# A change to a kernel

A Trainium2 kernel in Tile. Each change is traced through the code before it is run; then its result is given, and at the end why.

## The inputs

From the reference program:

~~~python
kernel_name = 'mk_gps_d2_gnn_r8_799b79'
~~~

The reference program's inputs, by name, type and shape:

~~~text
x: float32 [1250, 1024]
src: int32 [21250]
dst: int32 [21250]
L0_gnn_W: float32 [1024, 1024]
L0_gnn_b: float32 [1024]
L0_mix_Wq: float32 [1024, 1024]
L0_mix_bq: float32 [1024]
L0_mix_Wk: float32 [1024, 1024]
L0_mix_bk: float32 [1024]
L0_mix_Wv: float32 [1024, 1024]
L0_mix_bv: float32 [1024]
L0_mix_Wo: float32 [1024, 1024]
L0_mix_bo: float32 [1024]
L0_mix_projection: float32 [16, 256, 64]
L0_ffn_router_gate: float32 [1024, 8]
L0_ffn_gate_w: float32 [8, 1024, 512]
L0_ffn_up_w: float32 [8, 1024, 512]
L0_ffn_down_w: float32 [8, 512, 1024]
L1_gnn_W_self0: float32 [1024, 1024]
L1_gnn_W_neigh0: float32 [1024, 1024]
L1_gnn_b0: float32 [1024]
L1_gnn_W_self1: float32 [1024, 1024]
L1_gnn_W_neigh1: float32 [1024, 1024]
L1_gnn_b1: float32 [1024]
L1_mix_Wq: float32 [1024, 1024]
L1_mix_bq: float32 [1024]
L1_mix_Wk: float32 [1024, 1024]
L1_mix_bk: float32 [1024]
L1_mix_Wv: float32 [1024, 1024]
L1_mix_bv: float32 [1024]
L1_mix_Wo: float32 [1024, 1024]
L1_mix_bo: float32 [1024]
L1_mix_P: float32 [16, 64, 64]
L1_ffn_w12: float32 [8, 512, 1024]
L1_ffn_w3: float32 [8, 1024, 256]
L1_ffn_gate_w: float32 [8, 1024]
~~~

## The kernel

This version passes the check below. Parts that the changes do not touch are left out, as marked.

~~~python
from contextlib import ExitStack
from itertools import islice
from types import SimpleNamespace
import concourse.bass as bass
import concourse.tile as tile
from concourse import mybir
from concourse.masks import make_identity
from concourse._compat import with_exitstack
F32 = mybir.dt.float32
F32R = mybir.dt.float32r
F16 = mybir.dt.float16
BF16 = mybir.dt.bfloat16
I32 = mybir.dt.int32
U32 = mybir.dt.uint32
AF = mybir.ActivationFunctionType
OP = mybir.AluOpType
AX = mybir.AxisListType
PSUM = bass.MemoryType.PSUM
DRAM = bass.MemoryType.DRAM
P = 128
N = 1250
D = 1024
KB = D // P
T = 10
TS = [min(P, N - P * t) for t in range(T)]
TOK = [slice(P * t, P * t + TS[t]) for t in range(T)]
CHUNKS = [(0, 418), (418, 416), (834, 416)]
GROUPS = [(0, 4), (4, 8), (8, 10)]
NE = 21250
EC = NE // P
EB = 8
ADJ_D = P * 12210
HEADS = 16
F0 = 256
E = 8
I0 = 512
H1 = 256
CAP = 391
SLOTS = 392
WIDTHS = [248, 296, 344, SLOTS]
B = 32
NI = 13
NG = 4
ROWS = NI * B
WAVES = [(0, 4), (4, 8), (8, 10)]
BLOCKS = 10
UC = 4
NU = 12
COLS = NU * UC
WIDTHS1 = [128, 192, 256, 320, 384, 448, 512]
COUNTS = [P * (c + 1) for c in range(UC)]
LN_EPS = 1e-5
EXACT = 4096.0
@with_exitstack
def tile_gps(ctx: ExitStack, tc: tile.TileContext, a: dict, out: bass.AP):
    nc = tc.nc
    const = ctx.enter_context(tc.tile_pool(name="const", bufs=1))
    e = SimpleNamespace(
        wpool=ctx.enter_context(tc.tile_pool(name="weights", bufs=3)),
        small=ctx.enter_context(tc.tile_pool(name="small", bufs=3)),
        psum=ctx.enter_context(tc.tile_pool(name="psum", bufs=8, space=PSUM)))
    dram = ctx.enter_context(tc.tile_pool(name="dram", bufs=1, space=DRAM))
    ctx.enter_context(nc.allow_low_precision(reason="0/1 matrices are exact in bf16, edge counts in float32r"))
    e.ident = const.tile([P, P], F32, name="ident")
    make_identity(nc, e.ident)
    e.eps_t = const.tile([P, 1], F32, name="eps_t")
    nc.vector.memset(e.eps_t, LN_EPS)
    e.iota8 = const.tile([P, T, E], F32, name="iota8")
    nc.gpsimd.iota(e.iota8, pattern=[[0, T], [1, E]], base=0, channel_multiplier=0,
                   allow_small_or_imprecise_dtypes=True)
    e.ones_r = const.tile([P, P], F32R, name="ones_r")
    nc.vector.tensor_scalar(e.ones_r, e.ident, 0.0, 1.0, op0=OP.mult, op1=OP.add)
    e.ones = e.ones_r.bitcast(F32)
    e.dinv = const.tile([P, T], F32, name="dinv")
    e.minv = const.tile([P, T], F32, name="minv")
    e.many = const.tile([1, 1], I32, name="many")
    e.x1n_d = dram.tile([N + 1, D], F32, name="x1n_d")
    e.y_d = dram.tile([E * ROWS + 1, D], F32, name="y_d")
    e.slot_of = const.tile([P, T, 2], I32, name="slot_of")
    e.wts = const.tile([P, T, 2], F32, name="wts")
    e.adj_d = [dram.tile([ADJ_D, 1], F32, name=f"adj{i}_d") for i in range(2)]
    e.key_d = dram.tile([EC + 1, P], F32, name="key_d")
    e.x3n_d = dram.tile([N, D], F32, name="x3n_d")
    e.res_d = [dram.tile([N, D], F32, name=f"res{i}_d") for i in range(4)]
# ... lines 85 to 88 left out
def network(tc: tile.TileContext, a: dict, out: bass.AP, env: SimpleNamespace, exact: bool):
# ... lines 90 to 94 left out
    AGG = F32 if exact else F32R
    turn = [0]
    def evac(dst, src):
        turn[0] += 1
        if turn[0] % 2:
            nc.scalar.copy(dst, src)
        else:
            nc.vector.tensor_copy(dst, src)
    def bank(name):
        return psum.tile([P, 512], F32, name=name, tag="bank")
    def load_w(src, c0, name, rows=D, queue=None):
        w = wpool.tile([P, rows // P, 512], F32, name=name, tag="w")
        (queue or nc.sync).dma_start(w, src[:, c0:c0 + 512].rearrange("(k p) f -> p k f", p=P))
        return w
    def bcast(pool, src, c0, n, name, **kw):
        b = pool.tile([P, n], F32, name=name, **kw)
        nc.sync.dma_start(b, bass.AP(tensor=src.tensor, offset=src.offset + c0, ap=[[0, P], [1, n]]))
        return b
    def layernorm(dst, x, ts, last_on_act=False):
        st = small.tile([P, 2, 6], F32, name="st")
        for j in range(2):
            nc.vector.bn_stats(st[:ts, j, :], x[:, j * 512:(j + 1) * 512])
        mv = small.tile([P, 2], F32, name="mv")
        nc.vector.bn_aggr(mv[:ts], st[:ts].rearrange("p a b -> p (a b)"))
        sd = small.tile([P, 1], F32, name="sd")
        nc.scalar.activation(sd[:ts], mv[:ts, 1:2], AF.Sqrt, bias=eps_t[:ts])
        rs = small.tile([P, 1], F32, name="rs")
        nc.vector.reciprocal(rs[:ts], sd[:ts])
        if last_on_act:
            mm = small.tile([P, 1], F32, name="mm")
# ... lines 125 to 128 left out
    def transpose_rows(dst, src, t, nblk):
        ts = TS[t]
        for b0 in range(0, nblk, 4):
            pt = bank("pt")
            for b in range(4):
                nc.tensor.transpose(pt[:, b * P:b * P + ts], src[:, (b0 + b) * P:(b0 + b + 1) * P], ident[:ts, :ts])
            evac(dst[:, b0:b0 + 4, TOK[t]], pt.rearrange("p (b q) -> p b q", b=4)[:, :, :ts])
    def rows_of(xT, t, w, name, nk=KB, cols=512):
        pr = bank(name)
        for k in range(nk):
            nc.tensor.matmul(pr[:TS[t], :cols], xT[:, k, TOK[t]], w[:, k, :], start=(k == 0), stop=(k == nk - 1))
        return pr
    def parts_of(pool, shape, name):
        return [pool.tile(shape, AGG, name=name + half) for half in (("",) if exact else ("_hi", "_lo"))]
    def split(parts, src, scale=None):
        if scale is None:
            nc.scalar.copy(parts[0], src)
        else:
            nc.scalar.activation(parts[0], src, AF.Copy, scale=scale)
        if not exact:
            if scale is None:
                nc.vector.tensor_sub(parts[1], src, parts[0].bitcast(F32))
            else:
                nc.vector.scalar_tensor_tensor(parts[1], src, scale, parts[0].bitcast(F32), op0=OP.mult,
                                               op1=OP.subtract)
    def residual(pool, i, t, cols, bias):
        xr = pool.tile([P, 512], F32, name="xr", bufs=3)
        nc.sync.dma_start(xr[:TS[t]], (a["x"] if i is None else env.res_d[i])[TOK[t], cols])
        nc.gpsimd.tensor_add(xr[:TS[t]], xr[:TS[t]], bias[:TS[t]])
        return xr
    def by_width(n, widths, work):
        if len(widths) == 1:
            return work(widths[0])
        m = len(widths) // 2
        with tc.If(n <= widths[m - 1]) as cmp:
            by_width(n, widths[:m], work)
        with cmp.Else():
            by_width(n, widths[m:], work)
    s_x0 = ExitStack()
    xT = s_x0.enter_context(tc.tile_pool(name="x0T", bufs=1)).tile([P, KB, N], F32, name="x0T")
    w0 = load_w(a["L0_mix_Wk"], 0, "wk", queue=nc.scalar), load_w(a["L0_mix_Wv"], 0, "wv", queue=nc.scalar)
    def first_rows(lnp, t):
        ts = TS[t]
        xt = lnp.tile([P, D], F32, name="xt")
        nc.sync.dma_start(xt[:ts], a["x"][TOK[t], :])
        xn = lnp.tile([P, D], F32, name="xn")
        layernorm(xn[:ts], xt[:ts], ts)
        transpose_rows(xT, xn[:ts], t, KB)
    def edge_keys(edp, ew, enp):
        ezero = enp.tile([P, 407], F32, name="ezero")
        nc.gpsimd.memset(ezero, 0.0)
        for i in range(2):
            nc.sync.dma_start(adj_d[i].rearrange("(p r c) o -> p r (c o)", p=P, c=407),
                              ezero.unsqueeze(1).to_broadcast([P, 30, 407]))
        ends = []
        for j, name in enumerate(("src", "dst")):
            ei = enp.tile([P, EC + 1], I32, name=name + "_i")
            if j == 0:
                nc.gpsimd.memset(ei[:, EC:EC + 1], N)
            else:
                nc.gpsimd.iota(ei[:, EC:EC + 1], pattern=[[0, 1]], base=0, channel_multiplier=1)
            nc.sync.dma_start(ei[:, 0:EC], a[name][0:EC * P].rearrange("(p c) -> p c", p=P))
            nc.sync.dma_start(ei[0:NE - EC * P, EC:EC + 1], a[name][EC * P:NE].rearrange("(p c) -> p c", c=1))
            ef = enp.tile([P, EC + 1], F32, name=name + "_f")
            nc.vector.tensor_copy(ef, ei)
            ends.append(ef)
        key = edp.tile([P, EC + 1], F32, name="key")
        nc.vector.scalar_tensor_tensor(key, ends[0], float(N), ends[1], op0=OP.mult, op1=OP.add)
        for c0 in range(0, EC + 1, P):
# ... lines 198 to 200 left out
            kt = ew.tile([P, P], F32, name="keyT")
# ... lines 202 to 204 left out
    def edge_blocks(edp, ew, key):
        spare = edp.tile([P, 1], F32, name="spare")
        nc.gpsimd.iota(spare, pattern=[[0, 1]], base=N * N, channel_multiplier=1, allow_small_or_imprecise_dtypes=True)
        weight = edp.tile([P, P], F32, name="weight")
# ... lines 209 to 211 left out
        cnt = edp.tile([P, EC + 1], F32, name="cnt")
        dup = edp.tile([P, EC + 1], F32, name="dup")
        cell = edp.tile([P, EC + 1], I32, name="cell")
        for b0 in range(0, EC + 1, EB):
            n = min(EB, EC + 1 - b0)
            bs = slice(b0, b0 + n)
            row = ew.tile([P, EB, P], F32, name="keyrow")
            nc.sync.dma_start(row[:, :n, :].rearrange("p c q -> p (c q)"),
                              bass.AP(tensor=key_d.tensor, offset=key_d.offset + b0 * P, ap=[[0, P], [1, n * P]]))
            for c in range(n):
                e = b0 + c
                eq = ew.tile([P, P], BF16, name="eq")
# ... lines 224 to 226 left out
            off = ew.tile([P, EB], F32, name="off")[:, :n]
# ... lines 228 to 236 left out
    def normalized_heads(pool, w, b, dstT, before=lambda t: None):
        ready = None
        for t in range(T):
# ... lines 240 to 244 left out
            q = pool.tile([P, 512], F32, name="q")
            ready = q
            nc.vector.tensor_add(q[:ts], pr[:ts], b[:ts])
            sq = pool.tile([P, 512], F32, name="sq")
            nc.scalar.activation(sq[:ts], q[:ts], AF.Square)
            nr = small.tile([P, 8], F32, name="nr")
# ... lines 251 to 253 left out
            rn = small.tile([P, 8], F32, name="rn")
# ... lines 255 to 259 left out
    with tc.tile_pool(name="edges", bufs=1, side="right") as edp, \
            tc.tile_pool(name="mix0", bufs=1, side="right") as mp, \
            tc.tile_pool(name="mix0w", bufs=2, side="right") as mw:
        projT = mp.tile([P, HEADS // 2, F0], F32, name="projT")
        nc.scalar.dma_start(projT, a["L0_mix_projection"])
        kv = mp.tile([P, HEADS, 2, 65], F32, name="kv")
        with tc.tile_pool(name="mix0k", bufs=1, side="right") as kp, ExitStack() as s_edges:
            blocks = iter(())
            for half in range(2):
# ... lines 269 to 272 left out
                knT = kp.tile([P, 4, N], F32, name="knT")
                v = kp.tile([P, T, 8, 65], F32, name="v")
                nc.gpsimd.memset(v[:, :, :, 64:65], 1.0)
                if half == 0:
                    with tc.tile_pool(name="ln0", bufs=2) as lnp:
# ... lines 278 to 288 left out
                def key_features(pair, j):
# ... lines 290 to 296 left out
                    for hh in range(2):
                        kf = kfs[2 * pair + hh, j] = kp.tile([P, 2, F0], F32, name=f"kf{hh}", bufs=6 + 2 * hh)
# ... lines 299 to 320 left out
                if half == 0 and not exact:
                    ew = s_edges.enter_context(tc.tile_pool(name="edgew", bufs=2))
                    with tc.tile_pool(name="ends", bufs=1) as enp:
                        blocks = edge_blocks(edp, ew, edge_keys(edp, ew, enp))
        attnT = s_at0.enter_context(tc.tile_pool(name="attn0T", bufs=1)).tile([P, KB, N], F32, name="attn0T")
        with tc.tile_pool(name="mix0q", bufs=1, side="right") as qp:
            for half in range(2):
                wq = load_w(a["L0_mix_Wq"], half * 512, "wq")
                bq = bcast(mw, a["L0_mix_bq"], half * 512, 512, "bqk")
                qnT = qp.tile([P, 4, N], F32, name="qnT")
# ... lines 331 to 333 left out
                def features(u):
# ... lines 335 to 337 left out
                    qf = feats[u] = qp.tile([P, 2, 2, 512], F32, name="qf", bufs=2)
# ... lines 339 to 346 left out
                def attend(u):
# ... lines 348 to 351 left out
                    if g == 0:
                        ats[pair] = qp.tile([P, T, P], F32, name="at", bufs=2)
                    at = ats[pair]
                    for hh in range(2):
# ... lines 356 to 361 left out
                        for i0, i1 in ([(0, 4)] if n == 512 else [(0, 1), (1, 2)]):
                            ts = TS[t0 + i0]
                            den = small.tile([P, 4], F32, name="den")
# ... lines 365 to 368 left out
                def turned(pair):
                    at = ats.pop(pair)
                    for t0, t1 in GROUPS:
                        pt = bank("pat")
                        for i, t in enumerate(range(t0, t1)):
                            nc.tensor.transpose(pt[:, i * P:i * P + TS[t]], at[:TS[t], t, :], ident[:TS[t], :TS[t]])
                        n = sum(TS[t0:t1])
                        nc.scalar.copy(attnT[:, half * 4 + pair, t0 * P:t0 * P + n], pt[:, :n])
# ... lines 377 to 387 left out
    adj = s_adj.enter_context(tc.tile_pool(name="adj", bufs=1, side="right")).tile([P, T, N], AGG, name="adj")
    with tc.tile_pool(name="wo0", bufs=1) as bp:
        tables = [d[0:N * N, :].rearrange("(s d) o -> s (d o)", d=N) for d in adj_d]
        most = bp.tile([P, T], F32, name="most")
        nc.vector.memset(most, 0.0)
        for s in range(T):
            for c0 in (0, N // 2):
                cols = slice(c0, c0 + N // 2)
                two = []
                for i in range(2):
                    two.append(bp.tile([P, N // 2], F32, name=f"table{i}", bufs=2))
# ... lines 399 to 410 left out
        if not exact:
            most1 = bp.tile([P, 1], F32, name="most1")
# ... lines 413 to 418 left out
    if not exact:
        with tc.tile_pool(name="deg", bufs=1) as dp:
            degs = dp.tile([2, N], F32, name="degs")
# ... lines 422 to 439 left out
    def loops(op):
        for s in range(T):
            own = adj[:TS[s], s, TOK[s]]
            nc.gpsimd.tensor_tensor(own, own.bitcast(F32), ident[:TS[s], :TS[s]], op=op)
    def aggregate(pa, by_node, parts, to, t0=None):
        for s in range(T):
            for i, part in enumerate(parts):
                edges = adj[:TS[s], s, to]
                feats = part[:TS[s], s, :] if by_node else part[:TS[s], s, t0]
                nc.tensor.matmul(pa, edges if by_node else feats, feats if by_node else edges,
                                 start=(s == 0 and i == 0), stop=(s == T - 1 and i == len(parts) - 1))
    def top2(pool, vals, nt):
        mx = pool.tile([P, nt, E], F32, name="mx")
        ix = pool.tile([P, nt, E], U32, name="ix")
# ... lines 454 to 456 left out
        ixf = pool.tile([P, nt, 2], F32, name="ixf")
        nc.vector.tensor_copy(ixf, ix[:, :, 0:2])
        oh = pool.tile([P, 2, nt, E], F32, name="oh")
# ... lines 460 to 463 left out
    def weigh(pool, oh, w, nt, name):
        g = pool.tile([P, nt, E], F32, name=name)
        g2 = pool.tile([P, nt, E], F32, name=name + "2")
        nc.vector.tensor_mul(g, oh[:, 0], w[:, :, 0:1].to_broadcast([P, nt, E]))
        nc.vector.tensor_mul(g2, oh[:, 1], w[:, :, 1:2].to_broadcast([P, nt, E]))
        nc.vector.tensor_add(g, g, g2)
        return g
    loops(OP.add)
    s_gcn, s_route, s_table = ExitStack(), ExitStack(), ExitStack()
    gp = s_gcn.enter_context(tc.tile_pool(name="gcn", bufs=1, side="right"))
    gw = s_gcn.enter_context(tc.tile_pool(name="gcnw", bufs=2, side="right"))
    def gcn_features(half):
        w = load_w(a["L0_gnn_W"], half * 512, "wgcn")
        b = bcast(gp, a["L0_gnn_b"], half * 512, 512, "bgcn")
        hn = parts_of(gp, [P, T, 512], "hn")
        for t in range(T):
            pr = rows_of(xT, t, w, "ph")
            split([h[:TS[t], t, :] for h in hn], pr[:TS[t]], dinv[:TS[t], t:t + 1])
        return hn, b
    def gcn_rows(t, hn, b, x, spread=False):
        pg = bank("pg")
        aggregate(pg[:TS[t]], True, hn, TOK[t])
        r = gw.tile([P, 512], F32, name="rgcn")
        nc.vector.scalar_tensor_tensor(r[:TS[t]], pg[:TS[t]], dinv[:TS[t], t:t + 1], b[:TS[t]],
                                       op0=OP.mult, op1=OP.add)
        if spread:
            nc.scalar.activation(r[:TS[t]], r[:TS[t]], AF.Relu)
            nc.gpsimd.tensor_add(x, r[:TS[t]], x)
        else:
            nc.vector.scalar_tensor_tensor(x, r[:TS[t]], 0.0, x, op0=OP.max, op1=OP.add)
    hn, b = gcn_features(0)
    for t in range(T):
        xr = gw.tile([P, 512], F32, name="xrg", bufs=3)
# ... lines 497 to 501 left out
    rp = s_route.enter_context(tc.tile_pool(name="route0", bufs=1))
    idx = rp.tile([P, E * NG], I32, name="idx")
    idx_q = rp.tile([P, 4, E * NG], I32, name="idx_q")
    taken = rp.tile([1, E], I32, name="taken")
    with tc.tile_pool(name="route0a", bufs=1) as ra, tc.tile_pool(name="route0w", bufs=2) as rw:
        zero = ra.tile([P, KB], F32, name="zero")
# ... lines 508 to 510 left out
        token = ra.tile([P, T, 2], F32, name="token")
        nc.gpsimd.iota(token, pattern=[[P, T], [0, 2]], base=1, channel_multiplier=1,
                       allow_small_or_imprecise_dtypes=True)
        slots = ra.tile([P, P], F32, name="slots")
        nc.gpsimd.iota(slots, pattern=[[1, P]], base=0, channel_multiplier=0, allow_small_or_imprecise_dtypes=True)
        quarter = ra.tile([P, 1], F32, name="quarter")
        for j in range(4):
            nc.vector.memset(quarter[j * B:(j + 1) * B], float(j))
        before = ra.tile([P, P], BF16, name="before")
# ... lines 520 to 522 left out
        rg = ra.tile([P, KB, E], F32, name="rg")
        nc.sync.dma_start(rg, a["L0_ffn_router_gate"].rearrange("(k p) e -> p k e", p=P))
        lg = ra.tile([P, T, E], F32, name="lg")
        nc.vector.memset(lg, 0.0)
        wts = env.wts
        expert = ra.tile([P, T, 2], F32, name="expert")
        g2 = ra.tile([P, T, 40], F32, name="g2")
        nc.vector.memset(g2, 0.0)
        oh2 = ra.tile([P, 2, T, 40], F32, name="oh2")
        nc.vector.memset(oh2, 0.0)
        gT = ra.tile([40, N], F32R, name="gT")
        ohT = ra.tile([40, 2, N], F32R, name="ohT")
        count = ra.tile([P, T, 2, 6], F32, name="count")
        nc.vector.memset(count, 0.0)
        counted = {}
        power = ra.tile([P, 1], F32, name="power")
        def normalise(t, xt):
            ts = TS[t]
            xn = rw.tile([P, D], F32, name="xn1")
            layernorm(xn[:ts], xt[:ts], ts, last_on_act=t < T - 1)
            if t == T - 1:
                tc.keep_in_program_order(nc.scalar.activation(power, eps_t, AF.Exp))
            nc.sync.dma_start(x1n_d[TOK[t], :], xn[:ts])
            return xn
        def logits(t, xn):
            ts = TS[t]
            xnt = rw.tile([P, KB, P], F32, name="xnt")
# ... lines 550 to 559 left out
        def choose(t0, t1):
            nt, tt = t1 - t0, slice(t0, t1)
            l = lg[:, tt, :]
            m = rw.tile([P, nt], F32, name="m")
# ... lines 564 to 571 left out
            den = rw.tile([P, nt], F32, name="dentop")
# ... lines 573 to 577 left out
            gr = rw.tile([P, nt, E], F32R, name="gr")
# ... lines 579 to 584 left out
        def turn_over(t0, t1):
            n = sum(TS[t0:t1])
            for src, dst in ((g2, gT), (oh2[:, 0], ohT[:, 0]), (oh2[:, 1], ohT[:, 1])):
                pt = bank("ptg")
                for i, t in enumerate(range(t0, t1)):
                    nc.tensor.transpose(pt[:40, i * P:i * P + TS[t]], src[:TS[t], t, :], ident[:TS[t], :TS[t]])
                nc.scalar.copy(dst[:, t0 * P:t0 * P + n], pt[:40, :n])
        def add_count(t, k, row, mask=None, op=None):
            n = row.shape[1]
            c = counted[t, k] = counted.get((t, k), -1) + 1
            junk = rw.tile([P, 512], BF16, name="junk")
            if mask is None:
                nc.vector.tensor_scalar(junk[:TS[t], :n], row, wts[:TS[t], t, k:k + 1], None, op0=op, op1=OP.add,
                                        accum_out=count[:TS[t], t, k, c:c + 1])
            else:
                nc.vector.scalar_tensor_tensor(junk[:TS[t], :n], row, wts[:TS[t], t, k:k + 1], mask, op0=OP.is_equal,
                                               op1=OP.mult, accum_out=count[:TS[t], t, k, c:c + 1])
# ... lines 602 to 615 left out
        def rank(wave):
            t0, t1 = WAVES[wave]
            for k in range(2):
                for t in range(t0):
                    compare(t, k, t0, t1)
                for t in range(t0, t1):
                    for w0, w1 in WAVES[:wave + 1]:
                        compare(t, k, w0, w1)
        ready, chosen = [], []
        for t in range(T + 2):
            if t < T:
                xt = rw.tile([P, D], F32, name="xt1", bufs=3)
# ... lines 628 to 643 left out
        tb = s_table.enter_context(tc.tile_pool(name="table", bufs=1, side="right"))
        spread = tb.tile([P, 4, P], F32, name="spread")
        nc.gpsimd.iota(spread.rearrange("p i (j r) -> p i j r", r=B), pattern=[[-B, 4], [0, 4], [-1, B]], base=0,
                       channel_multiplier=1, allow_small_or_imprecise_dtypes=True)
        above = ra.tile([P, T, 2], F32, name="above")
        nc.vector.tensor_reduce(above, count, AX.X, OP.add)
        keep = ra.tile([P, T, 2], F32, name="keep")
        nc.vector.tensor_scalar(keep, above, CAP - 0.5, None, op0=OP.is_gt)
        grp = ra.tile([P, T, 2], F32, name="grp")
# ... lines 653 to 655 left out
        place = ra.tile([P, T, 2], F32, name="place")
# ... lines 657 to 659 left out
        hit = tb.tile([P, T, 2, E * NG], F32, name="hit")
        nc.vector.tensor_tensor(hit, slots[:, :E * NG].unsqueeze(1).unsqueeze(1).to_broadcast([P, T, 2, E * NG]),
                                grp.unsqueeze(3).to_broadcast([P, T, 2, E * NG]), op=OP.is_equal)
        what = tb.tile([P, T, 2, E * NG], F32R, name="what")
        nc.vector.tensor_mul(what, hit, token.unsqueeze(3).to_broadcast([P, T, 2, E * NG]))
        at = tb.tile([P, T, 2, P], F32R, name="at_slot")
# ... lines 666 to 673 left out
        spread_r = tb.tile([P, 4, P], F32R, name="spread_r")
        nc.vector.tensor_scalar(spread_r, spread, 0.0, None, op0=OP.is_equal)
        row = ra.tile([P, E * NG], F32R, name="row")
        lone = ra.tile([P, E * NG], F32, name="lone")
# ... lines 678 to 680 left out
        full = ra.tile([P, E * NG], F32R, name="full")
# ... lines 682 to 684 left out
        took = ra.tile([1, E], F32, name="took")
# ... lines 686 to 690 left out
        four = ra.tile([P, 4, E * NG], F32, name="four")
# ... lines 692 to 694 left out
        nc.vector.scalar_tensor_tensor(above, expert, float(ROWS), above, op0=OP.mult, op1=OP.add)
# ... lines 696 to 701 left out
    rows1 = s_rows.enter_context(tc.tile_pool(name="rows1", bufs=3, side="right"))
    loops(OP.subtract)
    with s_route:
        quarters = x1n_d.rearrange("n (j f) -> (n j) f", j=4)
        with tc.tile_pool(name="moe0", bufs=1) as mp:
            def first_columns():
                xeT = mp.tile([P, KB, ROWS], F32, name="xeT", bufs=2)
                room = [mp.tile([P, NI, B, KB], F32, name=n).rearrange("p i c b -> p (i c b)") for n in ("xq", "ye")]
# ... lines 710 to 721 left out
            def rows_for(e):
                xq = mp.tile([P, NI, B, KB], F32, name="xq")
                for i in range(NI):
                    g = e * NG + i // 4
                    nc.gpsimd.indirect_dma_start(
                        out=xq[:, i].rearrange("p c b -> p (c b)"), out_offset=None, in_=quarters,
                        in_offset=bass.IndirectOffsetOnAxis(ap=idx_q[:, i % 4, g:g + 1], axis=0))
                return xq
            def columns(xq):
                xeT = mp.tile([P, KB, ROWS], F32, name="xeT", bufs=2)
                for i0 in range(0, NI, 4):
                    i1 = min(i0 + 4, NI)
                    nc.vector.transpose(xeT.rearrange("p b (i r) -> p i b r", r=B)[:, i0:i1],
                                        xq[:, i0:i1].rearrange("p i c b -> p i b c"))
                return xeT
            def weights(e):
                wg, wu = (wpool.tile([P, KB, I0], F32, name=n, tag="w") for n in ("wg", "wu"))
                for w, name in ((wg, "gate"), (wu, "up")):
                    nc.sync.dma_start(w, a[f"L0_ffn_{name}_w"][e].rearrange("(p k) f -> p k f", k=KB))
                wd = mp.tile([P, I0 // P, D], F32, name="wd")
                load = (nc.sync if e else nc.scalar).dma_start(wd, a["L0_ffn_down_w"][e].rearrange("(k p) f -> p k f", p=P))
                if e == 0:
                    tc.keep_in_program_order(load)
                return wg, wu, wd
# ... lines 746 to 748 left out
            for e in range(E):
                wg, wu, wd = ws
                hT = mp.tile([P, I0 // P, SLOTS], F32, name="hT")
                if e + 1 < E:
                    xq = rows_for(e + 1)
                for i in range(I0 // P):
                    ic = slice(i * P, (i + 1) * P)
                    pg, pu = bank("pgate"), bank("pup")
                    sg = mp.tile([P, SLOTS], F32, name="sg", bufs=2)
                    def gate_up(n):
                        for pw, w in ((pg, wg), (pu, wu)):
                            for k in range(KB):
                                nc.tensor.matmul(pw[:, :n], w[:, k, ic], xeT[:, k, :n],
                                                 start=(k == 0), stop=(k == KB - 1))
                        nc.scalar.activation(sg[:, :n], pg[:, :n], AF.Silu)
                        nc.vector.tensor_mul(hT[:, i, :n], sg[:, :n], pu[:, :n])
                    by_width(number[e], WIDTHS, gate_up)
                    if i == 1:
                        wdb = mp.tile([P, I0 // P, KB, P], F32, name="wdb")
# ... lines 768 to 771 left out
                ye = mp.tile([P, NI, B, KB], F32, name="ye")
                for b0 in range(0, KB, 4):
                    pys = [bank("py") for _ in range(4)]
                    def down(n):
                        for b, py in enumerate(pys, b0):
                            for i in range(I0 // P):
                                nc.tensor.matmul(py[:, :n], wdb[:, i, b, :], hT[:, i, :n],
                                                 start=(i == 0), stop=(i == I0 // P - 1))
                            nc.vector.memset(py[:, n:ROWS], 0.0)
                            nc.vector.transpose(ye[:, :, :, b], py[:, :ROWS].rearrange("p (i r) -> p i r", r=B))
# ... lines 782 to 788 left out
    root = small.tile([P, 1], F32, name="root")
    tc.keep_in_program_order(nc.scalar.activation(root, eps_t, AF.Sqrt))
    s_moe = ExitStack()
    mp1 = s_moe.enter_context(tc.tile_pool(name="route1", bufs=1))
    gw = mp1.tile([P, KB, E], F32, name="gw")
    nc.sync.dma_start(gw, a["L1_ffn_gate_w"].rearrange("(k p) e -> p k e", p=P))
    sc = mp1.tile([P, T, E], F32, name="sc")
    nc.vector.memset(sc, 0.0)
    s_pick = ExitStack()
    pk = s_pick.enter_context(tc.tile_pool(name="pick1", bufs=1))
    oh = pk.tile([P, 2, T, E], F32, name="oh1")
    wts = pk.tile([P, 2, T], F32, name="wts1")
    both = pk.tile([P, T, E], BF16, name="both")
    so_far = pk.tile([P, T, E], BF16, name="so_far")
    nc.vector.memset(so_far[:, 0, :], 0.0)
    s_x1 = ExitStack()
    xT = s_x1.enter_context(tc.tile_pool(name="x1T", bufs=1)).tile([P, KB, N], F32, name="x1T")
    with tc.tile_pool(name="mix1", bufs=1) as mp:
        projT = mp.tile([P, KB, P], F32, name="proj1")
# ... lines 808 to 810 left out
        kv = mp.tile([P, KB, P], F32, name="kv1")
        nc.vector.memset(kv, 0.0)
        bqT = mp.tile([P, KB], F32, name="bqT")
        nc.sync.dma_start(bqT, a["L1_mix_bq"])
        bkT = mp.tile([P, KB], F32, name="bkT")
        nc.sync.dma_start(bkT, a["L1_mix_bk"])
        def heads_T(pool, w, b, half, pair):
            qT = pool.tile([P, N], F32, name="qT")
            for c0, n in CHUNKS:
                pq = bank("pqT")
                for k in range(KB):
                    nc.tensor.matmul(pq[:, :n], w[:, k, pair * P:(pair + 1) * P], xT[:, k, c0:c0 + n],
                                     start=(k == 0), stop=(k == KB - 1))
                nc.scalar.activation(qT[:, c0:c0 + n], pq[:, :n], AF.Identity,
                                     bias=b[:, half * 4 + pair:half * 4 + pair + 1])
            return qT
        with tc.tile_pool(name="mix1k", bufs=1) as kp:
            for half in range(2):
# ... lines 829 to 834 left out
                v = kp.tile([P, T, 512], F32, name="v1")
                s_ln = ExitStack()
                if half == 0:
                    lnp = s_ln.enter_context(tc.tile_pool(name="ln1", bufs=2))
                for t in range(T):
                    if half == 0:
                        ts = TS[t]
                        xt = rows1.tile([P, D], F32, name="xt2")
# ... lines 843 to 846 left out
                        for k in range(2):
                            yt = lnp.tile([P, D], F32, name=f"yt{k}")
# ... lines 849 to 862 left out
                kq = s_k.enter_context(tc.tile_pool(name="mix1h", bufs=2))
                for pair in range(4):
                    hp = half * 4 + pair
                    kT = heads_T(kq, wk, bkT, half, pair)
                    kf = kq.tile([P, T, P], F32, name="kf1")
# ... lines 868 to 885 left out
        with tc.tile_pool(name="attn1T", bufs=1) as ap_:
            attnT = ap_.tile([P, KB, N], F32, name="attn1T")
            with tc.tile_pool(name="mix1q", bufs=2) as qp:
                for half in range(2):
                    wq = load_w(a["L1_mix_Wq"], half * 512, "wq1")
                    for pair in range(4):
                        hp = half * 4 + pair
                        qT = heads_T(qp, wq, bqT, half, pair)
                        qfs = [qp.tile([P, 418], F32, name="qf1", bufs=4) for _ in CHUNKS]
# ... lines 895 to 902 left out
            with tc.tile_pool(name="wo1", bufs=1) as bp:
# ... lines 904 to 913 left out
    h1T = s_sage.enter_context(tc.tile_pool(name="h1T", bufs=1, side="right")).tile([P, KB, N], F32, name="h1T")
    with tc.tile_pool(name="sage0", bufs=1) as sp, tc.tile_pool(name="sage0w", bufs=2) as sw:
        b0T = sp.tile([P, KB], F32, name="b0T")
        nc.sync.dma_start(b0T, a["L1_gnn_b0"])
        mrow = sp.tile([P, N], F32, name="mrow")
        for t0, t1 in GROUPS:
            n = sum(TS[t0:t1])
            pm = bank("pmrow")
            for i, t in enumerate(range(t0, t1)):
                diag = sw.tile([P, P], F32, name="diag")
# ... lines 924 to 928 left out
        for half in range(2):
            wn = load_w(a["L1_gnn_W_neigh0"], half * 512, "wn")
            w = load_w(a["L1_gnn_W_self0"], half * 512, "ws")
            for quarter in range(2):
# ... lines 933 to 937 left out
                for f in range(2):
                    fb = half * 4 + quarter * 2 + f
                    for c0, n in CHUNKS:
# ... lines 941 to 945 left out
                        sm = sw.tile([P, 418], F32, name="sm", bufs=1)
# ... lines 947 to 950 left out
    def logits1(t, xn):
        ts = TS[t]
        xnt = pw.tile([P, KB, P], F32, name="xnt1", bufs=1)
        for b0 in (0, 4):
            pt = bank("pt3")
            for b in range(4):
                nc.tensor.transpose(pt[:, b * P:b * P + ts], xn[:ts, (b0 + b) * P:(b0 + b + 1) * P], ident[:ts, :ts])
            evac(xnt[:, b0:b0 + 4, :ts], pt.rearrange("p (b q) -> p b q", b=4)[:, :, :ts])
        pl = bank("psc")
        for k in range(KB):
            nc.tensor.matmul(pl[:ts, :E], xnt[:, k, :ts], gw[:, k, :], start=(k == 0), stop=(k == KB - 1))
        nc.vector.tensor_copy(sc[:ts, t, :], pl[:ts, :E])
    def choose1(t0, t1):
# ... lines 964 to 966 left out
        pr2 = pw.tile([P, nt, 2], F32, name="pr2")
        nc.vector.tensor_sub(pr2, mx[:, :, 0:2], mx[:, :, 0:1].to_broadcast([P, nt, 2]))
        nc.scalar.activation(pr2, pr2, AF.Exp)
        den = pw.tile([P, nt], F32, name="den1")
# ... lines 971 to 976 left out
    with tc.tile_pool(name="sage1", bufs=1) as sp, tc.tile_pool(name="pick1w", bufs=2) as pw:
        for half in range(2):
# ... lines 979 to 986 left out
            if half:
                rows = wpool.tile([P, 4, D], F32, name="rows", tag="w")
# ... lines 989 to 1016 left out
    mp2 = s_moe.enter_context(tc.tile_pool(name="units1", bufs=1, side="right"))
    idx = mp2.tile([P, UC], I32, name="idx1")
    idx_q = mp2.tile([P, UC, COLS], I32, name="idx_q1")
    idx_s = mp2.tile([P, COLS], I32, name="idx_s1")
    gate = mp2.tile([P, COLS], F32, name="gate1")
    unit_e = mp2.tile([1, NU], I32, name="unit_e")
    taken = mp2.tile([1, NU], I32, name="taken1")
    with tc.tile_pool(name="cells", bufs=1) as cp:
        order = cp.tile([P, P], BF16, name="order")
# ... lines 1026 to 1028 left out
        ones_b = cp.tile([P, P], BF16, name="ones_b")
        nc.vector.memset(ones_b, 1.0)
        token1 = cp.tile([P, T], F32, name="token_1")
        nc.gpsimd.iota(token1, pattern=[[P, T]], base=1, channel_multiplier=1, allow_small_or_imprecise_dtypes=True)
        count = cp.tile([P, P], F32, name="count1")
        nc.gpsimd.iota(count, pattern=[[1, P]], base=0, channel_multiplier=0, allow_small_or_imprecise_dtypes=True)
        spread = cp.tile([P, 4, P], F32, name="spread1")
        nc.gpsimd.iota(spread.rearrange("p i (j r) -> p i j r", r=B), pattern=[[-B, 4], [0, 4], [-1, B]], base=0,
                       channel_multiplier=1, allow_small_or_imprecise_dtypes=True)
        spread_r = cp.tile([P, 4, P], F32R, name="spread1_r")
        nc.vector.tensor_scalar(spread_r, spread, 0.0, None, op0=OP.is_equal)
        quarter = cp.tile([P, 1], F32, name="quarter1")
        for j in range(4):
            nc.vector.memset(quarter[j * B:(j + 1) * B], float(j))
        steps = cp.tile([P, BLOCKS], F32, name="steps")
        nc.vector.tensor_scalar(steps, count[:, :BLOCKS], float(P), 0.5, op0=OP.mult, op1=OP.add)
        full = cp.tile([P, BLOCKS - 1], F32, name="full1")
        nc.vector.tensor_scalar(full, count[:, :BLOCKS - 1], float(P), P - 0.5, op0=OP.mult, op1=OP.add)
        run = [cp.tile([P, 16], F32, name=f"run{i}") for i in range(2)]
# ... lines 1048 to 1050 left out
        for t in range(T):
            o = pR[:TS[t], t * E:(t + 1) * E]
            nc.tensor.matmul(o, order[:TS[t], :TS[t]], both[:TS[t], t, :], start=True, stop=(t == 0))
            if t:
                nc.tensor.matmul(o, ones_b[:, :TS[t]], so_far[:, t, :], start=False, stop=True)
# ... lines 1056 to 1058 left out
        ahead = cp.tile([P, T, E], F32, name="ahead")
# ... lines 1060 to 1062 left out
        pick = cp.tile([P, 2, T, E], F32, name="pick")
        nc.vector.tensor_mul(pick, oh, ahead.unsqueeze(1).to_broadcast([P, 2, T, E]))
        rank = cp.tile([P, 2, T], F32, name="rank")
        nc.vector.tensor_reduce(rank, pick, AX.X, OP.add)
        over = cp.tile([P, 2, T, BLOCKS - 1], F32, name="over")
        nc.vector.tensor_tensor(over, rank.unsqueeze(3).to_broadcast([P, 2, T, BLOCKS - 1]),
                                full.unsqueeze(1).unsqueeze(1).to_broadcast([P, 2, T, BLOCKS - 1]), op=OP.is_gt)
        block = cp.tile([P, 2, T], F32, name="block")
        nc.vector.tensor_reduce(block, over, AX.X, OP.add)
        pos = cp.tile([P, 2, T], F32, name="pos")
        nc.vector.scalar_tensor_tensor(pos, block, -float(P), rank, op0=OP.mult, op1=OP.add)
        blocks = cp.tile([P, E, BLOCKS], F32, name="blocks")
        nc.vector.tensor_tensor(blocks, pN[:, :E].unsqueeze(2).to_broadcast([P, E, BLOCKS]),
                                steps.unsqueeze(1).to_broadcast([P, E, BLOCKS]), op=OP.is_gt)
        nb = cp.tile([P, E], F32, name="nb")
        nc.vector.tensor_reduce(nb, blocks, AX.X, OP.add)
        more = cp.tile([P, E], F32, name="more")
# ... lines 1080 to 1085 left out
        of_unit = cp.tile([1, NU, E], F32, name="of_unit")
        nc.vector.tensor_tensor(of_unit, count[0:1, :NU].unsqueeze(2).to_broadcast([1, NU, E]),
                                run[1][0:1, 8:16].unsqueeze(1).to_broadcast([1, NU, E]), op=OP.is_ge)
        its = cp.tile([1, NU], F32, name="its")
        nc.vector.tensor_reduce(its, of_unit, AX.X, OP.add)
        nc.vector.tensor_scalar(unit_e, its, E - 1.0, None, op0=OP.min)
        per = cp.tile([P, 2, E], F32, name="per")
        each = cp.tile([P, E], F32, name="each")
# ... lines 1094 to 1097 left out
        mine = cp.tile([P, 2, 2, T], F32, name="mine")
        pick2 = cp.tile([P, 2, 2 * T, E], F32, name="pick2")
# ... lines 1100 to 1103 left out
        nth = cp.tile([P, 2, T], F32, name="nth")
        nc.vector.tensor_tensor(nth, rank, room, op=OP.is_ge)
        third = cp.tile([P, 2, T], F32, name="third")
# ... lines 1107 to 1112 left out
        w_hi = cp.tile([P, 2, T], F32R, name="w_hi")
        nc.vector.tensor_copy(w_hi, wts)
        w_lo = cp.tile([P, 2, T], F32, name="w_lo")
        nc.vector.tensor_sub(w_lo, wts, w_hi.bitcast(F32))
        at = cp.tile([P, 2, T, P], F32R, name="at_pos")
        hit = cp.tile([P, 2, T, COLS], F32, name="hit_cell")
        what = cp.tile([P, 2, T, 3, COLS], F32R, name="what1")
        pt = bank("ptab1")
        for t0 in range(0, T, 2):
# ... lines 1122 to 1130 left out
            for t in range(t0, t0 + 2):
                for k in range(2):
                    nc.tensor.matmul(pt[:, :3 * COLS], at[:TS[t], k, t, :],
                                     what[:TS[t], k, t].rearrange("p a g -> p (a g)"),
                                     start=(t == 0 and k == 0), stop=(t == T - 1 and k == 1))
        row = cp.tile([P, COLS], F32R, name="row1")
        nc.vector.tensor_scalar(row, pt[:, :COLS], -1.0, 0.0, op0=OP.add, op1=OP.max)
        nc.vector.tensor_copy(idx, row[:, :UC].bitcast(F32))
        used = cp.tile([P, COLS], F32R, name="used")
        nc.vector.tensor_scalar(used, pt[:, :COLS], 0.5, None, op0=OP.is_gt)
        pf = bank("pused")
        nc.tensor.matmul(pf[:, :COLS], env.ones_r, used, start=True, stop=True)
        took = cp.tile([1, NU], F32, name="took1")
# ... lines 1144 to 1148 left out
        four = cp.tile([P, UC, COLS], F32, name="four1")
# ... lines 1150 to 1152 left out
        none = cp.tile([P, COLS], F32, name="none")
# ... lines 1154 to 1160 left out
    with tc.tile_pool(name="moe1", bufs=2) as ep:
        SP, ACT = mybir.EngineType.SP, mybir.EngineType.Activation
        def load_unit(w, which, queue):
            queue.dma_start(w[0], a["L1_ffn_w12"][bass.ds(which, 1)].rearrange("e (p k) f -> p (e k) f", k=KB))
            queue.dma_start(w[1], a["L1_ffn_w3"][bass.ds(which, 1)].rearrange("e (k p) f -> p (e k) f", p=P))
        def places():
            return (wpool.tile([P, KB, 2 * H1], F32, name="w12", tag="w"),
                    ep.tile([P, H1 // P, D], F32, name="w3", bufs=3))
        def expert_of(u, engine):
            return nc.values_load(unit_e[0:1, u:u + 1], engines=(engine,), min_val=0, max_val=E - 1)
        ws = places()
        load_unit(ws, expert_of(0, SP), nc.sync)
        xe = ep.tile([P, UC, D], F32, name="xe1", bufs=1)
        for c in range(UC):
            nc.gpsimd.indirect_dma_start(
                out=xe[:, c], out_offset=None, in_=env.x3n_d,
                in_offset=bass.IndirectOffsetOnAxis(ap=idx[:, c:c + 1], axis=0))
        number = [nc.values_load(taken[0:1, u:u + 1], min_val=0, max_val=UC * P) for u in range(NU)]
        queues = [(nc.sync, SP) if u > 2 else (nc.scalar, ACT) for u in range(NU)]
        which = [None] + [expert_of(u, queues[u][1]) for u in range(1, NU)]
        def when(u, work):
            if u < 5:
                return work()
            with tc.If(number[u] >= 1):
                work()
        xeT = ep.tile([P, KB, UC * P], F32, name="xeT1")
        def turn_first(n):
            for c in range(n // P):
                for b0 in (0, 4):
                    pt = bank("pte1")
                    for b in range(4):
                        nc.tensor.transpose(pt[:, b * P:(b + 1) * P], xe[:, c, b0 + b::KB], ident)
                    evac(xeT[:, b0:b0 + 4, c * P:(c + 1) * P], pt.rearrange("p (b q) -> p b q", b=4))
        def fetch(u):
            xq = ep.tile([P, UC * 4, B, KB], F32, name="xq1")
            def work(n):
                for i in range(n // B):
                    nc.gpsimd.indirect_dma_start(
                        out=xq[:, i].rearrange("p c b -> p (c b)"), out_offset=None, in_=quarters3,
                        in_offset=bass.IndirectOffsetOnAxis(
                            ap=idx_q[:, i % 4, u * UC + i // 4:u * UC + i // 4 + 1], axis=0))
            when(u, lambda: by_width(number[u], COUNTS, work))
            return xq
        by_width(number[0], COUNTS, turn_first)
        coming = [fetch(1)]
        for u in range(NU):
            later = u + 1 < NU
            if u + 2 < NU:
                coming.append(fetch(u + 2))
            if later:
                xq = coming.pop(0)
                xeT2 = ep.tile([P, KB, UC * P], F32, name="xeT1")
                ws2 = places()
            w12, w3 = ws
            hT = ep.tile([P, H1 // P, UC * P], F32, name="h3T")
            def turn(n):
                for c in range(n // P):
                    i0, i1 = 4 * c, 4 * c + 4
                    nc.vector.transpose(xeT2.rearrange("p b (i r) -> p i b r", r=B)[:, i0:i1],
                                        xq[:, i0:i1].rearrange("p i c b -> p i b c"))
            def unit():
                if later:
                    when(u + 1, lambda: load_unit(ws2, which[u + 1], queues[u + 1][0]))
                for i in range(H1 // P):
                    def gate_up(n):
                        m = -(-n // P) * P
                        p1, p2 = bank("p1"), bank("p2")
                        for pw_, off in ((p1, 0), (p2, H1)):
                            for k in range(KB):
                                nc.tensor.matmul(pw_[:, :n], w12[:, k, off + i * P:off + (i + 1) * P], xeT[:, k, :n],
                                                 start=(k == 0), stop=(k == KB - 1))
                        sg = ep.tile([P, UC * P], F32, name="sg1")
                        nc.scalar.activation(sg[:, :n], p1[:, :n], AF.Silu)
                        nc.vector.tensor_mul(hT[:, i, :n], sg[:, :n], p2[:, :n])
                        if n < m:
                            nc.vector.memset(hT[:, i, n:m], 0.0)
                    by_width(number[u], WIDTHS1, gate_up)
                if later:
                    when(u + 1, lambda: by_width(number[u + 1], COUNTS, turn))
                def down(n):
                    sent = []
                    for c in range(n // P):
                        ye = ep.tile([P, D], F32, name="ye1", bufs=6)
                        own = gate[:, u * UC + c:u * UC + c + 1]
                        for half in range(2):
                            py = bank("py1")
                            for i in range(H1 // P):
                                nc.tensor.matmul(py, hT[:, i, c * P:(c + 1) * P], w3[:, i, half * 512:(half + 1) * 512],
                                                 start=(i == 0), stop=(i == H1 // P - 1))
                            if half:
                                nc.scalar.activation(ye[:, 512:], py, AF.Copy, scale=own)
                            else:
                                nc.vector.tensor_scalar(ye[:, :512], py, own, None, op0=OP.mult)
                        add = nc.gpsimd.indirect_dma_start(
                            out=out, out_offset=bass.IndirectOffsetOnAxis(
                                ap=idx_s[:, u * UC + c:u * UC + c + 1], axis=0),
                            in_=ye, in_offset=None, bounds_check=N - 1, oob_is_err=False, compute_op=OP.add)
                        for other in sent:
                            tc.declare_no_dep(add.ins, other.ins, reason="no token is twice at an expert")
                        sent.append(add)
                by_width(number[u], COUNTS, down)
            when(u, unit)
            if later:
                xeT, ws = xeT2, ws2
    s_moe.close()
def _columns(v):
    return v.reshape(KB, P).T
def _pairs(w):
    h, f, d = w.shape
    return w.reshape(h // 2, 2, f, d).transpose(1, 3, 0, 2).reshape(2 * d, h // 2, f)
_LAYOUT = {
# ... lines 1272 to 1279 left out
    "L1_gnn_b0": _columns,
    "L1_ffn_w12": lambda w: w.transpose(0, 2, 1),
    "L1_ffn_w3": lambda w: w.transpose(0, 2, 1),
    "L1_ffn_gate_w": lambda w: w.T,
}
def kernel(**inputs):
# ... lines 1286 to 1292 left out
    for name, v in inputs.items():
# ... lines 1294 to 1296 left out
        args[name] = nc.dram_tensor(f"in_{name}_dram", v.shape, _mybir.dt.from_np(v.dtype), kind="ExternalInput").ap()
    out = nc.dram_tensor("out_0_dram", (N, D), _mybir.dt.float32, kind="ExternalOutput").ap()
# ... lines 1299 to 1303 left out
~~~

## The check

Each version is built for the chip and then run in the instruction-level simulator with its race detector on. The run must end, and the outputs must be finite and agree with the reference within bounds. A version can fail by a data race, a semaphore race, a deadlock, NaN or inf, wrong values, a read of memory that it has not written, or a refusal by the build. The simulator fills memory that was never written with NaN and refuses most reads of bytes that still belong to an earlier tile. Tile gives a tile its slot at its first write; tiles of one tag take their slots in the order in which the code first writes them, while other ready work may be reordered; a deadlock over slots is found when the kernel is built.

## Change 1, to the kernel above

~~~diff
--- before.py
+++ after.py
@@ -47,7 +47,6 @@
 UC = 4
 NU = 12
 COLS = NU * UC
-WIDTHS1 = [128, 192, 256, 320, 384, 448, 512]
 COUNTS = [P * (c + 1) for c in range(UC)]
 LN_EPS = 1e-5
 EXACT = 4096.0
@@ -1161,8 +1160,9 @@
     with tc.tile_pool(name="moe1", bufs=2) as ep:
         SP, ACT = mybir.EngineType.SP, mybir.EngineType.Activation
         def load_unit(w, which, queue):
-            queue.dma_start(w[0], a["L1_ffn_w12"][bass.ds(which, 1)].rearrange("e (p k) f -> p (e k) f", k=KB))
-            queue.dma_start(w[1], a["L1_ffn_w3"][bass.ds(which, 1)].rearrange("e (k p) f -> p (e k) f", p=P))
+            for part, name, order in ((w[0], "w12", "e (p k) f -> p (e k) f"), (w[1], "w3", "e (k p) f -> p (e k) f")):
+                tc.keep_in_program_order(queue.dma_start(
+                    part, a["L1_ffn_" + name][bass.ds(which, 1)].rearrange(order, p=P)))
         def places():
             return (wpool.tile([P, KB, 2 * H1], F32, name="w12", tag="w"),
                     ep.tile([P, H1 // P, D], F32, name="w3", bufs=3))
@@ -1172,9 +1172,9 @@
         load_unit(ws, expert_of(0, SP), nc.sync)
         xe = ep.tile([P, UC, D], F32, name="xe1", bufs=1)
         for c in range(UC):
-            nc.gpsimd.indirect_dma_start(
+            tc.keep_in_program_order(nc.gpsimd.indirect_dma_start(
                 out=xe[:, c], out_offset=None, in_=env.x3n_d,
-                in_offset=bass.IndirectOffsetOnAxis(ap=idx[:, c:c + 1], axis=0))
+                in_offset=bass.IndirectOffsetOnAxis(ap=idx[:, c:c + 1], axis=0)))
         number = [nc.values_load(taken[0:1, u:u + 1], min_val=0, max_val=UC * P) for u in range(NU)]
         queues = [(nc.sync, SP) if u > 2 else (nc.scalar, ACT) for u in range(NU)]
         which = [None] + [expert_of(u, queues[u][1]) for u in range(1, NU)]
@@ -1202,8 +1202,7 @@
             when(u, lambda: by_width(number[u], COUNTS, work))
             return xq
         by_width(number[0], COUNTS, turn_first)
-        coming = [fetch(1)]
-        for u in range(NU):
+        def units_from(u, xeT, ws, coming):
             later = u + 1 < NU
             if u + 2 < NU:
                 coming.append(fetch(u + 2))
@@ -1223,7 +1222,6 @@
                     when(u + 1, lambda: load_unit(ws2, which[u + 1], queues[u + 1][0]))
                 for i in range(H1 // P):
                     def gate_up(n):
-                        m = -(-n // P) * P
                         p1, p2 = bank("p1"), bank("p2")
                         for pw_, off in ((p1, 0), (p2, H1)):
                             for k in range(KB):
@@ -1232,9 +1230,7 @@
                         sg = ep.tile([P, UC * P], F32, name="sg1")
                         nc.scalar.activation(sg[:, :n], p1[:, :n], AF.Silu)
                         nc.vector.tensor_mul(hT[:, i, :n], sg[:, :n], p2[:, :n])
-                        if n < m:
-                            nc.vector.memset(hT[:, i, n:m], 0.0)
-                    by_width(number[u], WIDTHS1, gate_up)
+                    by_width(number[u], COUNTS, gate_up)
                 if later:
                     when(u + 1, lambda: by_width(number[u + 1], COUNTS, turn))
                 def down(n):
@@ -1259,9 +1255,10 @@
                             tc.declare_no_dep(add.ins, other.ins, reason="no token is twice at an expert")
                         sent.append(add)
                 by_width(number[u], COUNTS, down)
+                if later:
+                    units_from(u + 1, xeT2, ws2, coming)
             when(u, unit)
-            if later:
-                xeT, ws = xeT2, ws2
+        units_from(0, xeT, ws, [fetch(1)])
     s_moe.close()
 def _columns(v):
     return v.reshape(KB, P).T
~~~

### Trace

1. The diff, hunk by hunk.
- Hunk 1: the constant `WIDTHS1` is removed.
- Hunk 2: `load_unit` becomes a loop over two DMAs, each wrapped in `tc.keep_in_program_order`. The `w12` rearrange now takes `p=P` instead of `k=KB`. It touches tag `"w"` (3 slots) and `w3` (3 slots).
- Hunk 3: the four gathers into `xe` (1 slot) are wrapped in `tc.keep_in_program_order`.
- Hunk 4: the `for u` loop becomes the function `units_from(u, xeT, ws, coming)`.
- Hunks 5 and 6: `m` and the `memset` of `hT[:, i, n:m]` are removed, and `gate_up` runs over `COUNTS`. They touch `hT`, `sg`, `xeT` and banks `p1`, `p2`.
- Hunk 7: `units_from(u + 1, ...)` is called at the end of `unit()`, and the first call is `units_from(0, xeT, ws, [fetch(1)])`.

2. Is `WIDTHS1` still used? Its one printed use was `by_width(number[u], WIDTHS1, gate_up)`, which hunk 6 replaces.

3. Does the rearrange keep the layout? The axis split by `(p k)` has 1024 rows. With `k=8`, p is 128, and with `p=128`, k is 8. The shape is `[128, 8, 512]` both ways and equals `w12`'s `[P, KB, 2 * H1]`. For `w3`, `(k p)` over 256 rows with `p=P` gives `[128, 2, 1024]`, the old pattern string. The names `"L1_ffn_" + name` give `L1_ffn_w12` and `L1_ffn_w3`. The loop variables `name` and `order` are local to `load_unit`.

4. Does `gate_up` read only written columns? `COUNTS` is [128, 256, 384, 512]. The writers of `xeT` are `by_width(number[0], COUNTS, turn_first)` for unit 0 and `by_width(number[u + 1], COUNTS, turn)` for later units. All use the same register and list as the reader.
- For a count of 150, old: `turn` wrote 256 columns, `gate_up` took 192, and the `memset` cleared 192:256.
- For 150, new: `gate_up` reads `xeT[:, k, :256]` and writes `hT[:, i, :256]`, and `down` reads c = 0, 1, which is columns 0:256.
- For 512: `pw_[:, :512]` is 512 fp32, one bank. `start=(k == 0)` opens each group in its own bank.

Reads and writes cover equal ranges, so no unwritten column of `hT` is left for the `memset` to fill.

5. Do the padding columns now carry bad values? Columns 192:256 of `hT` in that example are now Silu times up of padding rows instead of zero. `row` is `max(pt - 1, 0)`, so an empty cell points at token 0, a finite row of `x3n_d`. The lines that fill `idx_q`, `gate` and `idx_s` are left out. The printed code already computed padding columns: a count of 150 had 42 of them inside width 192, all in the block c = 1. Each column of `hT[:, i, c * P:(c + 1) * P]` becomes one partition of `py`, is scaled by `own`, and is scattered with `bounds_check=N - 1, oob_is_err=False`. An empty cell is treated by its own `gate` and `idx_s` entry, whichever column it is, so the new padding rows take that path. The removed `memset` had only `tensor_mul` as a neighbour on VectorE, and the matmuls of `down` now depend on `tensor_mul` directly.

6. Does the recursion keep the names right? `xq`, `xeT2`, `ws2`, `hT` and `u` are now locals of each call, and `turn`, `gate_up` and `down` close over them. For u = 0: `coming` is [fetch(1)], gains fetch(2), and pops fetch(1). For u = 5: it gains fetch(7) and pops fetch(6). For u = 10: `u + 2 < NU` is false, and it pops fetch(11). For u = 11: `later` is false, and nothing is popped or called. The trace order of instructions equals the old loop's order, because the next unit starts after `by_width(number[u], COUNTS, down)`.

7. What is skipped now? `when` opens no `tc.If` for u < 5. For u = 5, `unit` lies in `tc.If(number[5] >= 1)`, and units 6 to 11 now lie inside it, each inside the one before. If `number[5]` is 0, all later units are skipped, even one with tokens. In the old code, `load_unit(ws2, ...)` and `turn` for unit u + 1 were already inside `unit()` of u, so unit u + 1 received weights only when unit u ran. `of_unit` compares the unit number with `run[1][0:1, 8:16]` by `is_ge` and sums, which hands out consecutive units expert by expert; the lines filling `run` and `taken` are left out. Under that order an empty unit has only empty units after it, and skipping them drops no token.

8. Are fetched rows written before they are read? `fetch(7)` is traced at the top of `units_from(5)`, outside the If of unit 5. `fetch(8)` is traced in `units_from(6)`, inside If 5. Its reader is `turn` in unit 7, under Ifs 5, 6, 7 and `number[8] >= 1`. The reader's conditions contain the writer's, which are If 5 and `number[8] >= 1`. The same holds for `fetch(11)`, written under Ifs 5 to 8 and read in unit 10.

9. Can nesting cause a deadlock over slots? A tile whose release had to wait for the end of an enclosing If would block the inner units.
- `xq1`, 2 slots: fetch(6) is written outside and last read by `turn` in unit 5, inside If 5. fetch(7) is live. fetch(8) needs a slot inside If 5, after that `turn`. It needs fetch(6)'s slot to be freed inside If 5.
- `xeT1`, 2 slots: unit 5's tile is written in unit 4, outside, and last read by `gate_up` inside If 5. Unit 6's is written inside If 5. Unit 7's is first written by `turn` in unit 6, inside If 6, and needs unit 5's slot.
- `h3T`, 2 slots: unit 5's tile is created outside and written inside If 5. Unit 7's needs that slot two levels deeper.
- `w12` and `w3`, 3 slots each: unit 8's load, in unit 7, needs unit 5's slot.

In the old code each If closed before the next unit, so a tile last read in If 5 was finished at the level where it was created. Now the tiles written outside If 5 have their last access inside a block that also holds the writes that need their slots. In program order every last read precedes the write that reuses the slot, so the data flow has no cycle. A cycle arises only if the release is placed after the whole If block, which Tile schedules as a discrete unit. The tiles of fetch(6) and fetch(7) are written on the outer level and the block may be skipped, so a release on the outer level is the consistent placement: fetch(6) and fetch(7) both hold `xq1` slots while If 5 is open, and the gather of fetch(8) has none.

10. Do the `keep_in_program_order` wrappers close a cycle? On the sync queue the `w12` load precedes the `w3` load, and each waits only for a slot from three units earlier. The `xe` gathers wait on `idx` and `x3n_d`, both written earlier. The wrappers free no slot and do not touch step 9.

11. Is the accumulate into `out` still ordered? `declare_no_dep` covers only `sent`, which is local to one `down` call. Scatters of different units keep their tracked dependency on `out`.

12. Weighing. Layout, widths, padding and skipped units close in steps 3 to 8. The open point is step 9: with two slots for `xq1`, both tiles created outside If 5 and a third first written inside it, the slot can come only from a release within the block. If releases follow the block, the build finds a slot deadlock on every schedule, first at fetch(8), before any simulation. If releases go inside, the version passes, with `xeT[:, k, :n]` as the riskiest new read, closed by `by_width(number[u + 1], COUNTS, turn)`. The deadlock is forecast as the more likely result.

Verdict before the run: it deadlocks (chance of passing: 36 in 100).

### Result

The version deadlocked.

~~~text
DeadlockException: Deadlock detected!
Tile xq1_19537 (needed by I-19538, BassTileConditionalBlock from kernel.py::1184) is waiting for a slot of tag 'xq1' (without tag= or offset=, a tile's tag is its name) of pool 'moe1' (bufs=2); all of that tag's slots are held by xq1_18650, xq1_19093.
If the tiles on a line above must be live at the same time, raise bufs= for their tag or give some of them another tag.
  line 1296, in kernel: with _tile.TileContext(nc) as tc:
~~~

## Trying a fix

Step 9 found it: `xq1_19537` fits `fetch(8)`, and `xq1_18650` and `xq1_19093` fit `fetch(6)` and `fetch(7)`, with `bufs=2`. `xeT1`, `w12` and `w3` share the fault. Fixed tiles taken before the nest need no release inside it and keep the nesting.

~~~diff
--- before.py
+++ after.py
@@ -1169,5 +1169,6 @@
         def expert_of(u, engine):
             return nc.values_load(unit_e[0:1, u:u + 1], engines=(engine,), min_val=0, max_val=E - 1)
-        ws = places()
+        spaces = [places() for _ in range(3)]
+        ws = spaces[0]
         load_unit(ws, expert_of(0, SP), nc.sync)
         xe = ep.tile([P, UC, D], F32, name="xe1", bufs=1)
@@ -1184,5 +1185,8 @@
             with tc.If(number[u] >= 1):
                 work()
-        xeT = ep.tile([P, KB, UC * P], F32, name="xeT1")
+        xeTs = [ep.tile([P, KB, UC * P], F32, name="xeT1") for _ in range(2)]
+        xqs = [ep.tile([P, UC * 4, B, KB], F32, name="xq1") for _ in range(2)]
+        hTs = [ep.tile([P, H1 // P, UC * P], F32, name="h3T") for _ in range(2)]
+        xeT = xeTs[0]
         def turn_first(n):
             for c in range(n // P):
@@ -1193,5 +1197,5 @@
                     evac(xeT[:, b0:b0 + 4, c * P:(c + 1) * P], pt.rearrange("p (b q) -> p b q", b=4))
         def fetch(u):
-            xq = ep.tile([P, UC * 4, B, KB], F32, name="xq1")
+            xq = xqs[u % 2]
             def work(n):
                 for i in range(n // B):
@@ -1209,8 +1213,8 @@
             if later:
                 xq = coming.pop(0)
-                xeT2 = ep.tile([P, KB, UC * P], F32, name="xeT1")
-                ws2 = places()
+                xeT2 = xeTs[(u + 1) % 2]
+                ws2 = spaces[(u + 1) % 3]
             w12, w3 = ws
-            hT = ep.tile([P, H1 // P, UC * P], F32, name="h3T")
+            hT = hTs[u % 2]
             def turn(n):
                 for c in range(n // P):
~~~

Every fixed tile is first written before the If of unit 5, so the nest asks for no slot of these tags. The two- and three-way turns match the old slot counts, and each overwrite follows the last read in program order, so tracked dependencies replace releases. Space is unchanged. The remaining risks are stale columns, which equal read and write widths exclude, and dependencies carried across seven nested Ifs. A pass is the more likely result. Chance of passing: 73 in 100.

The patched version passed the check.

The run confirms that the nest builds and passes with the tiles of these five kinds taken before it, while `sg1`, `ye1` and the banks are still taken inside; the patched version was not run on a chip. The patch cures the fault for the check and keeps all of the change, with two or three tiles per tag as before. It gives up Tile's own turn of slots, and with it the refusal of an earlier unit's stale bytes. The hunks for `xeT1`, `h3T`, `w12` and `w3` were not tested alone.

## Why change 1 failed

The deciding rule is Tile's, borne out by the message: an If block is scheduled as one unit, so a tile written before it and read inside it keeps its slot until the block ends. Work inside the block that needs that slot can then never get it, although program order has no cycle. Before the change the same `fetch` and the same slot counts were enough, because each unit's If closed before the next `fetch`.

On a chip. The build stops while the instructions are being ordered, so no program exists and nothing reaches a chip.

The trace in hindsight. Step 9 decided it. Its release after the block was a guess about the builder, which the deadlock settles. Its shortages of `xeT1`, `w12` and `w3` were not run by themselves; the patched version removes them all together.

Two steps are false, without effect. Step 5, "only `tensor_mul` as a neighbour on VectorE": after i = 1 the next VectorE work is `nc.vector.transpose` in `turn`, or `tensor_scalar` in `down`. Step 10, "waits only for a slot from three units earlier": `w12` of units 0 to 2 takes slots of earlier tiles of tag `"w"`, and each load needs its expert number from `unit_e`.

Steps 5 and 7 rested on left-out lines. The patched version keeps the padding columns and the whole nest of units 6 to 11, and its pass supports both steps for the check's inputs.

To carry over. When a change moves work inside a `tc.If`, such as the later trips of a loop, count for each pool tag the tiles written before the block and used inside it, plus the most tiles first written inside it that are live at one time. With nested blocks, count in the same way at each level: a tile written before an inner block and used in it is live until that inner block ends. If that exceeds `bufs`, expect a slot deadlock at build even when program order has no cycle.
